# Token embedding, span merging, RWKV mixing and product-key memory attention layer

A Trainium2 kernel in raw Bass, and a series of changes to it. Each change is traced through the code, then its result is given.

After a setup phase that builds constants, gathers embeddings and merges spans, every engine runs the same sequence of windows over 128 batch items. Window t overlaps the front of item t + 1, the tail of item t, one dense unit w = t − 4 in 32 chunks, and the attention of item t − 8. Four of the eight heads are computed densely by the tensor, scalar and vector engines from `combo` and `table`; the other four gather rows from HBM into `picks` on the Pool queue, and the tensor engine sums them. The sync engine moves `rows_d`, `kv_d`, `h1_d`, `xn_d` and the chunk data between HBM and SBUF. In the windows, ordering between engines and DMAs is by explicit semaphores whose thresholds are mostly computed from t, w and c.

## The inputs

The reference program's inputs, by name, type and shape:

~~~text
x: int32 [128, 128]
L0_tok_spans0: int32 [1024, 4]
L0_tok_spans1: int32 [1024, 4]
L0_tok_spans2: int32 [1024, 4]
L0_tok_emb_table: float32 [8000, 192]
L0_tok_w_down: float32 [192, 64]
L0_tok_b_down: float32 [64]
L0_tok_wc1: float32 [64, 256]
L0_tok_bc1: float32 [256]
L0_tok_wc2: float32 [256, 64]
L0_tok_bc2: float32 [64]
L0_attn_time_w: float32 [512]
L0_attn_time_mix_k: float32 [1, 1, 64]
L0_attn_time_mix_v: float32 [1, 1, 64]
L0_attn_time_mix_r: float32 [1, 1, 64]
L0_attn_Wk: float32 [64, 64]
L0_attn_Wv: float32 [64, 64]
L0_attn_Wr: float32 [64, 64]
L0_attn_Wo: float32 [64, 64]
L0_ffn_Wq_pk: float32 [64, 512]
L0_ffn_pk_keys: float32 [2, 64, 8, 32]
L0_ffn_Wq: float32 [64, 512]
L0_ffn_keys_table: float32 [32768, 64]
L0_ffn_values_table: float32 [32768, 64]
L0_ffn_Wo: float32 [512, 64]
~~~

## The kernel

This version passes the check below. Parts that the changes do not touch are left out, as marked.

~~~python
from contextlib import ExitStack
import concourse.bass as bass
from concourse import mybir
import numpy as np
F32 = mybir.dt.float32
BF16 = mybir.dt.bfloat16
I32 = mybir.dt.int32
U32 = mybir.dt.uint32
U16 = mybir.dt.uint16
ALU = mybir.AluOpType
ACT = mybir.ActivationFunctionType
AX = mybir.AxisListType
P = 128
B, T, C = 128, 128, 64
N_TOK = B * T
VOCAB, D_EMB = 8000, 192
N_SPAN, SPAN, ROUNDS = 1024, 4, 3
PAD = -100.0
EPS = 1e-5
HEADS, KEYS, TOPK = 8, 64, 16
NUM_KV = KEYS * KEYS
D_KEY = 32
TIME_LEN = 512
NEG = -3.0e38
MASKED = -1.0e30
BLOCK = 4
BT = BLOCK * T
DENSE, PICKED = 4, 4
UNITS = (B // BLOCK) * DENSE
CI, CJ = 16, 8
NI, NJ = KEYS // CI, KEYS // CJ
CHUNKS = NI * NJ
SLOTS = 2 * CHUNKS
HALF = CHUNKS // 2
SIDE0_ROWS, SIDE1_ROWS = 4 * CI, 4 * CJ
ROWS = SIDE0_ROWS + SIDE1_ROWS
SIDE_ROWS = 4 * KEYS
LOAD_HALF = 16 * (NI + NJ // 2 + 1)
TABLES = 16 * (DENSE * 2 * NJ * NI + 2 * PICKED)
CODE = 32
GROUP = P // TOPK
TILES = T // GROUP
GATHERS = PICKED * TILES
FOLDS = ((25, 25), (12, 13), (6, 7), (3, 4), (2, 2), (1, 1))
XOR_SLOTS = (14, 15, 17, 18, 19, 20, 21, 22)
TREE = 9
STAIR_STEPS = 11
NEWTON = 3
def gather_slot(n):
    return 39 + n // 2 if n < 6 else 36 + n
RUNS = [TOPK // (a + 1) for a in range(TOPK)]
STARTS = [sum(RUNS[:a]) for a in range(TOPK)]
PAIRS = sum(RUNS)
def wait(eng, sem, value):
    if isinstance(value, int) and value <= 0:
        return
    eng.wait_ge(sem, value)
def tower(nc, x, spans0, spans1, spans2, emb_table, w_down, b_down, wc1, bc1, wc2, bc2,
          time_w, mix_k, mix_v, mix_r, Wk, Wv, Wr, Wo, Wq_pk, pk_keys, Wq, keys_table,
          values_table, Wo_ffn, out):
    ctx = ExitStack()
    with ctx:
        def sb(name, shape, dt):
            return ctx.enter_context(nc.sbuf_tensor(name, shape, dt))
        def pb(name):
            return ctx.enter_context(nc.psum_tensor(name, [P, 512], F32))
        def sem(name):
            return ctx.enter_context(nc.semaphore(name))
        def dram(name, shape, dt):
            return nc.dram_tensor(name, shape, dt, kind="Internal").ap()
        buf_d = dram("buf_d", (N_TOK, C), F32)
        tgt_d = dram("tgt_d", (ROUNDS, N_SPAN), F32)
        tw_d = dram("tw_d", (2, T), F32)
        tab_d = dram("tab_d", (DENSE, P, CHUNKS, P), F32)
        pick_d = [dram(f"pick_d{g}", (NUM_KV, P), F32) for g in range(PICKED)]
        rows_d = dram("rows_d", (UNITS, 2 * SIDE_ROWS, BT), BF16)
        kv_d = dram("kv_d", (B // BLOCK * HEADS, P, BT), F32)
        h1_d = dram("h1_d", (B, T, C), F32)
        xn_d = dram("xn_d", (B, C, T), F32)
# ... lines 80 to 84 left out
        combo = scratch_s[:, 0:8192].bitcast(BF16).rearrange("p (c t) -> p c t", c=CHUNKS)
        picks = scratch_s[:, 8192:16384].rearrange("p (g n d) -> p g n d", g=PICKED, n=TILES)
        table = table_s[:, :].rearrange("p (c d) -> p c d", c=CHUNKS)
        hot = hot_s[:, :].bitcast(U16).rearrange("p (s h i a) -> p s h i a", s=2, h=DENSE, i=KEYS)
        parts = parts_s[:, :].bitcast(BF16)
# ... lines 90 to 99 left out
        junk = scratch_s[:, 7168:7168 + 1024]
        src_t = scratch_s[:, 8192:8192 + 2048].rearrange("p (g s d) -> p g s d", g=8, s=SPAN)
        mean_t = scratch_s[:, 10240:10240 + 512].rearrange("p (g d) -> p g d", g=8)
        hidT = scratch_s[:, 11776:11776 + 2048].rearrange("p (m n) -> p m n", m=2)
        comp_t = scratch_s[:, 13824:13824 + 512].rearrange("p (g d) -> p g d", g=8)
        tgt_row = hot_s[:, 0:ROUNDS * N_SPAN].rearrange("p (r n) -> p r n", r=ROUNDS)
        later = hot_s[:, 3072:3072 + 1024]
        id_f = sb("id_f", [P, P], F32)
        id_b = sb("id_b", [P, P], BF16)
        flip = scratch_s[:, 14336:14336 + P]
        triT = sb("triT", [P, P], F32)
        toepT = sb("toepT", [P, P], F32)
        toep_raw = scratch_s[:, 14464:14464 + P]
        toep_mid = scratch_s[:, 14592:14592 + P]
        causal = sb("causal", [P, P], F32)
        sel_s = sb("sel_s", [ROWS, P], BF16)
        sel_d = sb("sel_d", [ROWS, P], BF16)
        key_code = sb("key_code", [P, KEYS, TOPK], U16)
        pair_no = sb("pair_no", [P, PAIRS, TOPK], U16)
        rank_no = sb("rank_no", [P, TOPK], U16)
        pick_t = sb("pick_t", [P, GROUP], F32)
        pick_n = sb("pick_n", [P, TILES], F32)
        pick_p = sb("pick_p", [P, GROUP], F32)
        fence_t = sb("fence_t", [P, 4], F32)
        order_p = sb("order_p", [P, PICKED + 1], F32)
        wd1 = scratch_s[:, 14720:14720 + C]
        wd2 = scratch_s[:, 14784:14784 + C]
        wc1_t = scratch_s[:, 14848:14848 + 256]
        wc2_t = scratch_s[:, 15104:15104 + 128].rearrange("p (m n) -> p m n", m=2)
        ones_r = scratch_s[:, 15232:15232 + P]
        bc2_t = scratch_s[:, 15360:15360 + C]
        pkq = table_s[:, 0:512]
        keys_t = table_s[:, 512:1024]
        pkqT = table_s[:, 1024:1280].rearrange("p (k c) -> p k c", k=4)
        keysT = table_s[:, 1280:1536].rearrange("p (k c) -> p k c", k=4)
        rowbufs = [table_s[:, 0:4096], scratch_s[:, 8192:8192 + 4096]]
        w_mix = sb("w_mix", [P, 3 * C], F32)
        mixes = sb("mixes", [P, 4], F32)
        wo_a = sb("wo_a", [C, C], F32)
        pk_m = sb("pk_m", [C, 2 * HEADS * KEYS], F32)
        wq_t = sb("wq_t", [C, HEADS * C], F32)
        wo_f = sb("wo_f", [P, HEADS, C], F32)
        ids_i = scratch_s[:, 15424:15424 + P].bitcast(I32)
        ids_f = scratch_s[:, 15552:15552 + P]
        ids_n = scratch_s[:, 15680:15680 + P]
        ids_u = scratch_s[:, 15808:15808 + P].bitcast(U32)
        sp_i = scratch_s[:, 15936:15936 + 96].bitcast(I32).rearrange("p (r m s) -> p r m s", r=ROUNDS, m=8)
        sp_f = scratch_s[:, 16032:16032 + 96].rearrange("p (r m s) -> p r m s", r=ROUNDS, m=8)
        sp_n = scratch_s[:, 16128:16128 + 96].rearrange("p (r m s) -> p r m s", r=ROUNDS, m=8)
# ... lines 149 to 155 left out
        E = sb("E", [P, 2, BT], F32)
        W = sb("W", [P, 4, BT], F32)
# ... lines 158 to 205 left out
        spread = sb("spread", [P, 2 * PICKED, GROUP, TOPK], F32)
        gidx = sb("gidx", [P, 2, GATHERS], U32)
        gweight = sb("gweight", [P, 2, GATHERS, GROUP], F32)
        kv_c = sb("kv_c", [P, HEADS, T], F32)
# ... lines 210 to 219 left out
        PS = pb("ps_s")
        PD = [pb("ps_d0"), pb("ps_d1")]
        PO = pb("ps_o")
        XA = pb("ps_a")
        XC = pb("ps_c")
        XO = pb("ps_x")
        GO = pb("ps_g")
        PG = [PS, GO]
        XAb = XA[:, :].bitcast(BF16)
        names = """loads_w loads_p loads_q loads_x loads_sp emb_in0 emb_in1 emb_in2 emb_in3 emb_tr
        emb_c1 emb_c2 emb_mm emb_out consts ids_ok sp_ok span_ok tw_w tw_in tgt_w
        tgt_in dup_ok buf_w src_in0 src_in1 masked summed mean_ok mean_tr mean_c hid_mm hid_ok comp_mm
        comp_ok scat_ok prep_step pk_tr pk_c pk_step pk_ok mix_ok toep_tr toep_c toep_mm toep_ok pick_c
        tab_w combo_in0 combo_in1 scores_ready test_ready exp_ready weights_ready pv_done kv_ready kv_w
        h0_in norm_step ve_ok lnv_ok guess_ok newton rstd_ok xn2_ok xn2_tr xxT_ok kvr_mm kclip_ok
        er_ok k_ok kv_ok scan_mm den_step rwkv_ok rw_tr rwT_ok proj_mm h1_ok xn_ok xn_tr xnT_ok h1_w xn_w
        sim_mm sim_ok topk_step up_ok cand_ok pair_ok rep_ok stair_step gap_ok
        count_step eexp_ok code_step z_ok rz_ok weight_ok lnz0_ok zinv_ok shift_step
        shifted_ok high_ok resid_ok mid_ok low_ok hot_ok tree_step
        pair_eq pair_mul fold_step spread_ok relay_mm gidx_ok gweight_ok order_ok gmm gkv_ok gkv_w
        rows_tr rows_c rows_w c_in q_mm q_ok
        att_mm vo_mm vo_ok masked_ok nmax_ok aexp_ok rsum_ok att_ok att_tr attT_ok o_mm res_ok out_w
        fence_v""".split()
        names += [f"pick{g}_in{hf}" for g in range(PICKED) for hf in range(2)]
        S = {n: sem(n) for n in names}
        block = ctx.enter_context(nc.Block())
# ... lines 246 to 249 left out
        def _(sp):
# ... lines 251 to 274 left out
            sp.dma_start(tw_d[0:1, :], time_w[None, TIME_LEN - T:]).then_inc(S["tw_w"], 16)
            sp.wait_ge(S["consts"], 17)
            sp.dma_start(tw_d[1:2, :], junk[0:1, 0:T]).then_inc(S["tw_w"], 16)
            sp.wait_ge(S["tw_w"], 32)
            tw_rows = bass.AP(tensor=tw_d.tensor, offset=0, ap=[[1, P], [1, P]])
            sp.dma_start(toep_raw, tw_rows).then_inc(S["tw_in"], 16)
            sp.wait_ge(S["sp_ok"], 1)
# ... lines 282 to 285 left out
                sp.dma_start(tgt_row[:, r], tgt_d[r:r + 1, :].to_broadcast([P, N_SPAN])).then_inc(
                    S["tgt_in"], 16)
            def order_tables(lo, hi):
                with sp.Fori(lo, hi) as h:
                    for kv, tab in enumerate((keys_v, vals_v)):
                        for j in range(CJ):
                            for i2 in range(NI):
                                sp.dma_start(
                                    tab_d[h, j * CI:(j + 1) * CI].rearrange(
                                        "i (g i2) d -> i g i2 d", i2=NI)[:, :, i2, kv * C:(kv + 1) * C],
                                    tab[h, j, :, :, i2, :]).then_inc(S["tab_w"], 16)
            for g in range(PICKED):
                for kv, tab in enumerate((keys_table, values_table)):
                    sp.dma_start(pick_d[g][:, kv * C:(kv + 1) * C],
                                 tab[(DENSE + g) * NUM_KV:(DENSE + g + 1) * NUM_KV, :]).then_inc(S["tab_w"], 16)
            order_tables(0, DENSE)
            for hf in range(2):
                sp.wait_ge(S["emb_out"], (P // 8) * (hf + 1))
                sp.dma_start(buf_d.rearrange("(p j) d -> p (j d)", p=P)[:, hf * 4096:(hf + 1) * 4096],
                             rowbufs[hf]).then_inc(S["buf_w"], 16)
            def snap(value):
                return value if isinstance(value, int) else sp.snap(value)
            def load_half(u, head, k, done, rows):
                wait(sp, S["pv_done"], done)
                sp.dma_start(table[:, k * HALF:(k + 1) * HALF], tab_d[head, :, k * HALF:(k + 1) * HALF, :]).then_inc(
                    S[f"combo_in{k}"], 16)
                if k == 0:
                    sp.wait_ge(S["rows_w"], rows)
                for g in range(NI):
                    src = rows_d[u, g * SIDE0_ROWS:(g + 1) * SIDE0_ROWS, :]
                    dst = combo[0:SIDE0_ROWS].rearrange("p (gj gi) t -> p gj gi t", gi=NI)[
                        :, k * (NJ // 2):(k + 1) * (NJ // 2), g, :]
                    sp.dma_start(dst, src[:, None, :].to_broadcast([SIDE0_ROWS, NJ // 2, BT])).then_inc(
                        S[f"combo_in{k}"], 16)
                for g in range(k * (NJ // 2), (k + 1) * (NJ // 2)):
                    src = rows_d[u, SIDE_ROWS + g * SIDE1_ROWS:SIDE_ROWS + (g + 1) * SIDE1_ROWS, :]
                    sp.dma_start(combo[SIDE0_ROWS:ROWS, g * NI:(g + 1) * NI, :],
                                 src[:, None, :].to_broadcast([SIDE1_ROWS, NI, BT])).then_inc(
                        S[f"combo_in{k}"], 16)
            def store_unit(u):
                at = snap(u // DENSE * HEADS + u % DENSE)
                sp.wait_ge(S["kv_ready"], u + 1)
                sp.dma_start(kv_d[bass.ds(at, 1)].rearrange("a p t -> (a p) t"), kv_out[:, :]).then_inc(S["kv_w"], 16)
            def window(t, par, F, Tl, Gp, Bb, Cc, first=False, opening=False, last=False):
                b, w, c = t + 1, t - 4, t - 8
                tb, tq = snap(t // BLOCK), snap(t % BLOCK)
                head, after = tq, snap((t + 1) % BLOCK)
                if F and isinstance(b, int) and b == 0:
                    sp.wait_ge(S["scat_ok"], ROUNDS * 8 * 16)
                    sp.dma_start(h0[:, :], buf_d[0:T, :]).then_inc(S["h0_in"], 16)
                if Bb and not opening:
                    store_unit(w - 1)
                if Bb:
                    load_half(w, head, 1, CHUNKS * w, 16 * t if Tl else 16 * B)
                if Cc:
                    for stored in ("h1_w", "xn_w", "gkv_w"):
                        sp.wait_ge(S[stored], 16 * (c + 1))
                    sp.dma_start(h1_c[:, :], h1_d[bass.ds(c, 1)].rearrange("a t c -> (a t) c")).then_inc(S["c_in"], 16)
                    sp.dma_start(xnT_c[:, :], xn_d[bass.ds(c, 1)].rearrange("a c t -> (a c) t")).then_inc(S["c_in"], 16)
                    sp.wait_ge(S["kv_w"], 16 * w if Bb else 16 * UNITS)
                    sp.dma_start(kv_c[:, :, :], kv_d[bass.ds((tb - 2) * HEADS, HEADS), :, bass.ds(tq * T, T)].rearrange(
                        "h p t -> p h t")).then_inc(S["c_in"], 16)
                if F:
                    sp.wait_ge(S["h1_ok"], b + 1)
                    nb = snap((b + 1) % B)
                    sp.dma_start(h0[:, :], buf_d[bass.ds(nb * T, T), :]).then_inc(S["h0_in"], 16)
                    sp.dma_start(h1_d[bass.ds(b, 1)].rearrange("a t c -> (a t) c"), h1[:, :]).then_inc(S["h1_w"], 16)
                    sp.wait_ge(S["xnT_ok"], b + 1)
                    sp.dma_start(xn_d[bass.ds(b, 1)].rearrange("a c t -> (a c) t"), xnT[:, :]).then_inc(S["xn_w"], 16)
                if Gp:
                    gb, gq = snap((t - 1) // BLOCK * HEADS + DENSE), snap((t - 1) % BLOCK * T)
                    sp.wait_ge(S["gkv_ok"], t)
                    sp.dma_start(kv_d[bass.ds(gb, PICKED), :, bass.ds(gq, T)].rearrange(
                        "h p t -> p h t"), kv_g[:, :, :]).then_inc(S["gkv_w"], 16)
                if Tl:
                    sp.wait_ge(S["rows_c"], 2 * (t + 1))
                    dst = rows_d[bass.ds(tb * DENSE, DENSE), :, bass.ds(tq * T, T)].rearrange(
                        "h (k p) t -> p (h k) t", p=P)
                    sp.dma_start(dst, rowsT.rearrange("p (k t) -> p k t", t=T)).then_inc(S["rows_w"], 16)
                if (Bb and not last) or first:
                    if first:
                        sp.wait_ge(S["tab_w"], TABLES)
                        sp.wait_ge(S["pk_ok"], 2)
                    load_half(w + 1, after, 0, CHUNKS * w + HALF if Bb else 0, 16 * t + 16 if Tl else 16 * B)
                if Cc:
                    sp.wait_ge(S["res_ok"], 2 * c + 2)
                    sp.dma_start(out[bass.ds(c, 1)].rearrange("a t c -> (a t) c"), res[:, :]).then_inc(S["out_w"], 16)
                if last:
                    store_unit(w)
            run_windows(sp, window)
            sp.wait_ge(S["out_w"], 16 * B)
            sp.wait_ge(S["kv_w"], 16 * UNITS)
            sp.wait_ge(S["gkv_w"], 16 * B)
            sp.wait_ge(S["tab_w"], TABLES)
            sp.wait_ge(S["rows_w"], 16 * B)
            sp.wait_ge(S["h1_w"], 16 * B)
            sp.wait_ge(S["xn_w"], 16 * B)
        @block.gpsimd
        def _(pool):
            g = nc.gpsimd
            cs = S["consts"]
            g.memset(id_f[:, :], 0.0).then_inc(cs, 1)
            g.memset(id_b[:, :], 0.0).then_inc(cs, 1)
# ... lines 389 to 392 left out
            g.memset(sel_d[:, :], 0.0).then_inc(cs, 1)
            g.memset(order_p[:, :], 0.0).then_inc(cs, 1)
            g.memset(junk[:, 0:T], 0.0).then_inc(cs, 1)
            g.memset(ones_r, 1.0).then_inc(cs, 1)
            g.memset(xxT[:, :], 0.0).then_inc(cs, 1)
            for n, m in enumerate((eT2[C:C + 1], meanT[C:C + 1])):
                pool.wait_ge(cs, 11 + n)
                g.memset(m, 1.0).then_inc(cs, 1)
            pool.wait_ge(cs, 13)
            g.iota(key_code[:, :, :], [[CODE, KEYS], [0, TOPK]], base=0, channel_multiplier=0,
                   allow_small_or_imprecise_dtypes=True).then_inc(cs, 1)
# ... lines 404 to 407 left out
            g.iota(later, [[1, N_SPAN]], base=0, channel_multiplier=-8,
                   allow_small_or_imprecise_dtypes=True).then_inc(cs, 1)
            pool.wait_ge(cs, 17)
            for m, base, step, op, fill in ((id_f[:, :], 0, -1, ALU.not_equal, 1.0),
                                            (id_b[:, :], 0, -1, ALU.not_equal, 1.0),
# ... lines 413 to 420 left out
            for m, s0, s1 in ((sel_s, (0, CI, 2 * CI), (SIDE0_ROWS, SIDE0_ROWS + CJ, SIDE0_ROWS + 2 * CJ)),
                              (sel_d, (3 * CI,), (SIDE0_ROWS + 3 * CJ,))):
                v = m[:, :].rearrange("r (j i) -> r j i", i=CI)
                for base, pat in [(s, [[0, CJ], [-1, CI]]) for s in s0] + [(s, [[-1, CJ], [0, CI]]) for s in s1]:
                    pool.wait_ge(cs, n)
                    g.affine_select(out=v, in_=v, pattern=pat, compare_op=ALU.not_equal, fill=1.0,
                                    base=-base, channel_multiplier=1).then_inc(cs, 1)
                    n += 1
            pool.wait_ge(S["ids_ok"], 1)
            for n in range(P // 4):
                wait(pool, S["emb_tr"], n - 3)
                for j in range(4):
                    g.indirect_dma_start(emb_t[:, n % 4, j, :], None, emb_table,
                                         bass.IndirectOffsetOnAxis(ids_u[:, 4 * n + j:4 * n + j + 1], 0)).then_inc(
                        S[f"emb_in{n % 4}"], 16)
            pool.wait_ge(S["buf_w"], 32)
            pool.wait_ge(S["span_ok"], 1)
            for r in range(ROUNDS):
                if r:
                    pool.wait_ge(S["scat_ok"], 128 * r)
                    pool.wait_ge(S["summed"], 4 * r)
                for m in range(8):
                    for s in range(SPAN):
                        g.indirect_dma_start(src_t[:, m, s, :], None, buf_d,
                                             bass.IndirectOffsetOnAxis(sp_u[:, r, m, s:s + 1], 0)).then_inc(
                            S[f"src_in{m // 4}"], 16)
                pool.wait_ge(S["dup_ok"], 1)
                for hf in range(2):
                    pool.wait_ge(S[f"src_in{hf}"], 16 * 16 * (r + 1))
                for m in range(8):
                    if m % 4 == 0:
                        pool.wait_ge(S["comp_ok"], 2 * r + m // 4 + 1)
                    g.indirect_dma_start(buf_d, bass.IndirectOffsetOnAxis(tg_u[:, r, m:m + 1], 0),
                                         comp_t[:, m, :], None, bounds_check=N_TOK - 1,
                                         oob_is_err=False).then_inc(S["scat_ok"], 16)
            pool.wait_ge(S["tab_w"], TABLES)
            def window(t, par, F, Tl, Gp, Bb, Cc, first=False, opening=False, last=False):
                if not Tl:
                    return
                pool.wait_ge(S["gidx_ok"], t + 1)
                for h in range(PICKED):
                    wait(pool, S["order_ok"], PICKED * (t - 1) + h + 1)
                    wait(pool, S["gmm"], PICKED * (t - 1) + h + 1)
                    g.tensor_tensor(order_p[:, h:h + 1], order_p[:, PICKED:], order_p[:, PICKED:], ALU.add).then_inc(S["order_ok"], 1)
                    for n in range(TILES):
                        at = h * TILES + n
                        g.indirect_dma_start(picks[:, h, n, :], None, pick_d[h],
                                             bass.IndirectOffsetOnAxis(gidx[:, par, at:at + 1], 0)).then_inc(
                            S[f"pick{h}_in{n // 8}"], 16)
            run_windows(pool, window)
        @block.tensor
        def _(pe):
            mm, tr = nc.tensor.matmul, nc.tensor.transpose
            def fence(column):
                mm(column, id_b[:, :], id_b[:, 0:1], start=True, stop=True)
            pe.wait_ge(S["consts"], 30)
            pe.wait_ge(S["loads_w"], 48)
            pe.wait_ge(S["loads_q"], 18 * 16)
            for k in range(4):
                tr(PG[0][:, k * C:(k + 1) * C], pkq[0:C, k * P:(k + 1) * P], id_f[0:C, 0:C])
                last = tr(PG[1][:, k * C:(k + 1) * C], keys_t[0:C, k * P:(k + 1) * P], id_f[0:C, 0:C])
            last.then_inc(S["pk_tr"], 1)
            pe.wait_ge(S["pk_c"], 2)
            for n in range(2 * HEADS):
                wait(pe, S["pk_step"], n)
                k, r = n // 4, (n % 4) * D_KEY
                last = mm(PD[n // HEADS][0:C, (n % HEADS) * KEYS:(n % HEADS + 1) * KEYS],
                          pkqT[r:r + D_KEY, k, :], keysT[r:r + D_KEY, k, :], start=True, stop=True)
                last.then_inc(S["pk_step"], 1)
            pe.wait_ge(S["tw_in"], 16)
            tr(PO[:, 0:P], toep_raw, id_f[:, :]).then_inc(S["toep_tr"], 1)
            pe.wait_ge(S["toep_c"], 1)
            mm(PO[:, P:2 * P], toep_mid, flip, start=True, stop=True).then_inc(S["toep_mm"], 1)
            with pe.Fori(0, P // 16) as i:
                for k in range(4):
                    n = 4 * i + k
                    pe.wait_ge(S[f"emb_in{k}"], 64 * (i + 1))
                    for j in range(4):
                        tr(PS[:, j * P:(j + 1) * P], emb_t[:, k, j, 0:P], id_f[:, :])
                        last = tr(PD[0][0:C, j * P:(j + 1) * P], emb_t[:, k, j, P:D_EMB], id_f[:, :])
# ... lines 501 to 512 left out
            for n in range(2 * ROUNDS):
                hf, first = n % 2, 4 * (n % 2)
                pe.wait_ge(S["mean_ok"], n + 1)
                for m in range(4):
                    last = tr((XA, XC)[hf][0:C, m * P:(m + 1) * P], mean_t[:, first + m, :], id_f[:, :])
                last.then_inc(S["mean_tr"], 1)
                pe.wait_ge(S["mean_c"], n + 1)
# ... lines 520 to 523 left out
                wait(pe, S["comp_ok"], n)
                for m in range(first, first + 4):
                    o = XO[:, m * C:(m + 1) * C]
                    for k in range(2):
# ... lines 528 to 532 left out
            def chunk_scores(c, w):
                if c % HALF == 0:
                    pe.wait_ge(S[f"combo_in{c // HALF}"], LOAD_HALF * (w + 1))
                wait(pe, S["exp_ready"], CHUNKS * w + c)
                mm(PS[:, :], sel_s[:, :], combo[0:ROWS, c, :], start=True, stop=True).then_inc(S["scores_ready"], 1)
            def chunk_test(c, w):
                wait(pe, S["weights_ready"], CHUNKS * w + c - 1)
                mm(PD[c % 2][:, :], sel_d[:, :], combo[0:ROWS, c, :], start=True, stop=True).then_inc(
                    S["test_ready"], 1)
            def chunk_sum(c, w):
                w, c = (w, c) if c >= 0 else (w - 1, c + CHUNKS)
                if c == 0:
                    wait(pe, S["kv_ready"], w)
                pe.wait_ge(S["weights_ready"], CHUNKS * w + c + 1)
                mm(PO[:, :], table[:, c, :], W[:, c % 4, :], start=c == 0, stop=c == CHUNKS - 1).then_inc(
                    S["pv_done"], 1)
            def gathered(s, t, b, par):
                for n in range(GATHERS):
                    if gather_slot(n) != (s if t is b else s + SLOTS):
                        continue
                    h, at = n // TILES, n % TILES
                    if n == 0:
                        pe.wait_ge(S["gweight_ok"], b + 1)
                        wait(pe, S["gkv_ok"], b)
                    if at % 8 == 0:
                        pe.wait_ge(S[f"pick{h}_in{at // 8}"], 128 * (b + 1))
                        fence(GO[:, n * GROUP:n * GROUP + 1])
                    ins = mm(GO[:, n * GROUP:(n + 1) * GROUP], picks[:, h, at, :], gweight[:, par, n, :],
                             start=True, stop=True)
                    if at == TILES - 1:
                        ins.then_inc(S["gmm"], 1)
            def front(s, b):
                if s == 7:
# ... lines 566 to 622 left out
            def attend(s, c, Tl):
                for hg, base in ((0, 30), (1, 46)):
                    n = 2 * c + hg
                    if s == base:
                        if hg == 0:
                            pe.wait_ge(S["c_in"], 48 * (c + 1))
                            if Tl:
                                pe.wait_ge(S["gweight_ok"], c + 9)
# ... lines 631 to 636 left out
                    if s == base + 2:
                        pe.wait_ge(S["q_ok"], n + 1)
                        wait(pe, S["vo_ok"], n)
                        wait(pe, S["res_ok"], n)
                        fence(XC[:, 0:1])
                        for h in range(4):
# ... lines 643 to 655 left out
                    if s == base + 16:
# ... lines 657 to 662 left out
                        last.then_inc(S["o_mm"], 1)
            def window(t, par, F, Tl, Gp, Bb, Cc, first=False, opening=False, last=False):
                w = t - 4
                for s in range(SLOTS):
                    c = s // 2
                    if Bb and s % 2 == 0:
                        chunk_test(c, w)
                        if c == 3:
                            chunk_sum(0, w)
                        if c != 2 and (c > 2 or not opening):
                            chunk_sum(c - 2, w)
                    if Bb and s % 2 == 1:
                        if c < CHUNKS - 1:
                            chunk_scores(c + 1, w)
                        elif not last:
                            chunk_scores(0, w + 1)
                    if Gp:
                        gathered(s, t, t - 1, 1 - par)
                    if F:
                        front(s, t + 1)
                    if Tl:
                        tail(s, t, F)
                        gathered(s, t, t, par)
                    if Cc:
                        attend(s, t - 8, Tl)
                if first:
                    chunk_scores(0, w + 1)
                if last:
                    chunk_sum(CHUNKS - 2, w)
                    chunk_sum(CHUNKS - 1, w)
            run_windows(pe, window)
        @block.scalar
        def _(act):
# ... lines 696 to 706 left out
            for hf in range(2):
                with act.Fori(0, P // 32) as i:
                    for k in range(4):
# ... lines 710 to 712 left out
                        act.wait_ge(S["emb_mm"], n + P // 8 * hf + 1)
                        a(rowbufs[hf][:, bass.ds(n * 4 * C, 4 * C)], XA[:, 0:4 * C], ACT.Copy).then_inc(
                            S["emb_out"], 1)
            for n in range(2 * ROUNDS):
# ... lines 717 to 724 left out
            def chunk_exp(c, w):
                act.wait_ge(S["scores_ready"], CHUNKS * w + c + 1)
                wait(act, S["weights_ready"], CHUNKS * w + c - 1)
                a(E[:, c % 2, :], PS[:, :], ACT.Exp).then_inc(S["exp_ready"], 1)
            def unit_out(u):
                act.wait_ge(S["pv_done"], CHUNKS * (u + 1))
                wait(act, S["kv_w"], 16 * u)
                a(kv_out[:, :], PO[:, :], ACT.Copy).then_inc(S["kv_ready"], 1)
            def gather_out(t):
                act.wait_ge(S["gmm"], PICKED * t)
                wait(act, S["gkv_w"], 16 * (t - 1))
                a(kv_g[:, :, :], GO[:, :].rearrange("p (h t) -> p h t", h=PICKED), ACT.Copy).then_inc(S["gkv_ok"], 1)
            def root(n):
                a(lnv[:, :], vareps[:, :], ACT.Ln).then_inc(S["lnv_ok"], 1)
                act.wait_ge(S["lnv_ok"], n + 1)
                a(guess[:, :], lnv[:, :], ACT.Exp, scale=-0.5).then_inc(S["guess_ok"], 1)
            def front(s, b):
# ... lines 742 to 758 left out
                if s == 33:
                    act.wait_ge(S["xn_tr"], b + 1)
                    wait(act, S["xn_w"], 16 * b)
                    a(xnT[:, :], XA[0:C, 0:P], ACT.Copy).then_inc(S["xnT_ok"], 1)
                for side, at in ((0, 35), (1, 37)):
# ... lines 764 to 775 left out
            def tail(s, t):
# ... lines 777 to 794 left out
                if s in (41, 43):
                    n = (s - 41) // 2
                    act.wait_ge(S["rows_tr"], 2 * t + n + 1)
                    if n == 0:
                        wait(act, S["rows_w"], 16 * t)
                    a(rowsT[:, n * 1024:(n + 1) * 1024], XAb[:, :], ACT.Copy).then_inc(S["rows_c"], 1)
            def attend(s, c):
                for hg, base in ((0, 30), (1, 46)):
# ... lines 803 to 820 left out
                    if s == base + 14:
                        act.wait_ge(S["att_tr"], n + 1)
                        a(attT[:, :, :], XC[:, :].rearrange("p (h t) -> p h t", h=4), ACT.Copy).then_inc(
                            S["attT_ok"], 1)
            def window(t, par, F, Tl, Gp, Bb, Cc, first=False, opening=False, last=False):
                w = t - 4
                for s in range(SLOTS):
                    if Bb and s % 2 == 0:
                        chunk_exp(s // 2, w)
                    if Bb and s == 3 and not opening:
                        unit_out(w - 1)
                    if Gp and s == 36:
                        gather_out(t)
                    if F:
                        front(s, t + 1)
                    if Tl:
                        tail(s, t)
                    if Cc:
                        attend(s, t - 8)
                if last:
                    unit_out(w)
            run_windows(act, window)
        @block.vector
        def _(dve):
# ... lines 845 to 847 left out
            def fence(chain):
                v.tensor_copy(fence_t[:, chain:chain + 1], fence_t[:, 3:4])
            prep_n = [0]
            def step(ins):
                prep_n[0] += 1
                ins.then_inc(S["prep_step"], 1)
                dve.wait_ge(S["prep_step"], prep_n[0])
            def from_end(f, n, size):
                step(v.tensor_scalar(n, f, 0.0, float(size), ALU.is_lt, ALU.mult))
                step(v.tensor_tensor(f, f, n, ALU.add))
# ... lines 858 to 878 left out
            v.tensor_copy(sp_u[:, :, :, :], sp_f[:, :, :, :]).then_inc(S["span_ok"], 1)
            dve.wait_ge(S["consts"], 30)
            grid = id_f[:, :].rearrange("p (n a) -> p n a", n=TILES)
            v.tensor_reduce(pick_t[:, :], grid.rearrange("p n a -> p a n"), AX.X, ALU.add).then_inc(S["pick_c"], 1)
# ... lines 883 to 922 left out
            def chunk_mask(c, w):
                dve.wait_ge(S["exp_ready"], CHUNKS * w + c + 1)
                dve.wait_ge(S["test_ready"], CHUNKS * w + c + 1)
                wait(dve, S["pv_done"], CHUNKS * w + c - 3)
                v.scalar_tensor_tensor(W[:, c % 4, :], PD[c % 2][:, :], float(TOPK), E[:, c % 2, :],
                                       op0=ALU.is_lt, op1=ALU.mult).then_inc(S["weights_ready"], 1)
            def newton(k, n):
                if k == 0:
                    dve.wait_ge(S["guess_ok"], n + 1)
                    v.tensor_scalar(newt[:, 0:1], vareps[:, :], guess[:, :], guess[:, :], ALU.mult,
                                    ALU.mult).then_inc(S["newton"], 1)
                if k == 1:
                    dve.wait_ge(S["newton"], 2 * n + 1)
                    v.tensor_scalar(newt[:, 1:2], newt[:, 0:1], -0.5, 1.5, ALU.mult, ALU.add).then_inc(
                        S["newton"], 1)
                if k == 2:
                    dve.wait_ge(S["newton"], 2 * n + 2)
                    v.tensor_scalar(rstd[:, :], newt[:, 1:2], guess[:, :], None, ALU.mult).then_inc(S["rstd_ok"], 1)
# ... lines 941 to 963 left out
            def front(s, b):
# ... lines 965 to 997 left out
                if s == 23:
                    dve.wait_ge(S["proj_mm"], b + 1)
                    wait(dve, S["h1_w"], 16 * b)
                    v.tensor_tensor(h1[:, :], h0[:, :], XA[:, 448:512], ALU.add).then_inc(S["h1_ok"], 1)
                if s == 24:
# ... lines 1003 to 1080 left out
            def tail(s, t, par):
# ... lines 1082 to 1156 left out
                if s in (17, 20):
                    dve.wait_ge(S["high_ok"] if s == 17 else S["mid_ok"], 2 * (t + 1))
                    for side, pt in enumerate((parts0, parts1)):
                        x_ = resid[:, side].rearrange("p h (g i) -> p h g i", i=(CI, CJ)[side])
# ... lines 1161 to 1197 left out
                if s == 16:
                    dve.wait_ge(S["relay_mm"], t + 1)
                    wait(dve, S["gmm"], PICKED * (t - 1))
                    v.tensor_copy(gidx[:, par, :], XC[:, 0:GATHERS]).then_inc(S["gidx_ok"], 1)
                    v.tensor_tensor(gweight[:, par], XC[:, GATHERS:2 * GATHERS, None].to_broadcast(
                        [P, GATHERS, GROUP]), pick_p[:, None, :].to_broadcast([P, GATHERS, GROUP]),
                                    ALU.mult).then_inc(S["gweight_ok"], 1)
            def attend(s, c):
                for hg, base in ((0, 30), (1, 46)):
# ... lines 1207 to 1220 left out
                    if s == base + 17:
# ... lines 1222 to 1224 left out
                        else:
                            dve.wait_ge(S["res_ok"], n)
                        v.tensor_tensor(res[:, :], (h1_c, res)[hg][:, :], XO[:, 256:256 + C], ALU.add).then_inc(
                            S["res_ok"], 1)
            def window(t, par, F, Tl, Gp, Bb, Cc, first=False, opening=False, last=False):
                w = t - 4
                for s in range(SLOTS):
                    if Bb and s % 2 == 0:
                        chunk_mask(s // 2, w)
                    if F:
                        front(s, t + 1)
                    if Tl:
                        tail(s, t, par)
                    if Cc:
                        attend(s, t - 8)
            run_windows(dve, window)
def run_windows(eng, window):
    window(-1, 1, True, False, False, False, False)
    window(0, 0, True, True, False, False, False)
    for t in (1, 2):
        window(t, t % 2, True, True, True, False, False)
    window(3, 1, True, True, True, False, False, first=True)
    window(4, 0, True, True, True, True, False, opening=True)
    for t in (5, 6, 7):
        window(t, t % 2, True, True, True, True, False)
    window(8, 0, True, True, True, True, True)
    with eng.Fori(4, B // 2 - 1) as i:
        window(2 * i + 1, 1, True, True, True, True, True)
        window(2 * i + 2, 0, True, True, True, True, True)
    window(B - 1, 1, False, True, True, True, True)
    window(B, 0, False, False, True, True, True)
    with eng.Fori(B + 1, B + 3) as t:
        window(t, 0, False, False, False, True, True)
    window(B + 3, 1, False, False, False, True, True, last=True)
    with eng.Fori(B + 4, B + 8) as t:
        window(t, 0, False, False, False, False, True)
_INS = ["x", "L0_tok_spans0", "L0_tok_spans1", "L0_tok_spans2", "L0_tok_emb_table", "L0_tok_w_down",
# ... lines 1262 to 1265 left out
def kernel(**inputs):
    import concourse.bacc as bacc
    from concourse.bass_utils import run_bass_kernel_spmd
    arrays = {f"in_{n}": np.ascontiguousarray(inputs[n]) for n in _INS}
    nc = bacc.Bacc("TRN2", target_bir_lowering=False, num_devices=1)
    args = [nc.dram_tensor(f"in_{n}", arrays[f"in_{n}"].shape, mybir.dt.from_np(arrays[f"in_{n}"].dtype),
                           kind="ExternalInput").ap() for n in _INS]
    out = nc.dram_tensor("out_h", (B, T, C), F32, kind="ExternalOutput").ap()
    tower(nc, *args, out)
    r = run_bass_kernel_spmd(nc, [arrays], core_ids=[0])
    return r.results[0]["out_h"]
~~~

## The check

Each version is built for the chip and then run in the instruction-level simulator with its race detector on. The run must end, and the outputs must be finite and agree with the reference within bounds. A version can fail by a data race (a PSUM bank conflict among them), a semaphore race, a deadlock, NaN or inf, wrong values, a read of memory that it has not written, or a refusal by the build. The simulator fills memory that was never written with NaN and refuses most reads of bytes that still belong to an earlier tile.

## Change 1, to the kernel above

~~~diff
--- before.py
+++ after.py
@@ -322,6 +322,8 @@
                     sp.dma_start(combo[SIDE0_ROWS:ROWS, g * NI:(g + 1) * NI, :],
                                  src[:, None, :].to_broadcast([SIDE1_ROWS, NI, BT])).then_inc(
                         S[f"combo_in{k}"], 16)
+                sp.dma_start(table[:, k * HALF:(k + 1) * HALF], tab_d[head, :, k * HALF:(k + 1) * HALF, :]).then_inc(
+                    S[f"combo_in{k}"], 16)
             def store_unit(u):
                 at = snap(u // DENSE * HEADS + u % DENSE)
                 sp.wait_ge(S["kv_ready"], u + 1)
@@ -338,13 +340,16 @@
                 if Bb:
                     load_half(w, head, 1, CHUNKS * w, 16 * t if Tl else 16 * B)
                 if Cc:
-                    for stored in ("h1_w", "xn_w", "gkv_w"):
-                        sp.wait_ge(S[stored], 16 * (c + 1))
+                    before, dense, gathered = snap(2 * c), snap(16 * w) if Bb else 16 * UNITS, snap(16 * (c + 1))
+                    wait(sp, S["res_ok"], before)
+                    sp.wait_ge(S["kv_w"], dense)
+                    sp.wait_ge(S["gkv_w"], gathered)
+                    sp.dma_start(kv_c[:, :, :], kv_d[bass.ds((tb - 2) * HEADS, HEADS), :, bass.ds(tq * T, T)].rearrange(
+                        "h p t -> p h t")).then_inc(S["c_in"], 16)
+                    sp.wait_ge(S["h1_w"], 16 * (c + 1))
+                    sp.wait_ge(S["xn_w"], 16 * (c + 1))
                     sp.dma_start(h1_c[:, :], h1_d[bass.ds(c, 1)].rearrange("a t c -> (a t) c")).then_inc(S["c_in"], 16)
                     sp.dma_start(xnT_c[:, :], xn_d[bass.ds(c, 1)].rearrange("a c t -> (a c) t")).then_inc(S["c_in"], 16)
-                    sp.wait_ge(S["kv_w"], 16 * w if Bb else 16 * UNITS)
-                    sp.dma_start(kv_c[:, :, :], kv_d[bass.ds((tb - 2) * HEADS, HEADS), :, bass.ds(tq * T, T)].rearrange(
-                        "h p t -> p h t")).then_inc(S["c_in"], 16)
                 if F:
                     sp.wait_ge(S["h1_ok"], b + 1)
                     nb = snap((b + 1) % B)
~~~

The change adds a second `table` copy at the end of `load_half`, also counted on `combo_in{k}`, and issues the `kv_c` load first in `Cc`, behind waits on `res_ok`, `kv_w` and `gkv_w`. Two things are to be checked: whether `LOAD_HALF` equals what one `load_half` call adds to `combo_in{k}`, and whether `kv_c` is overwritten only after the previous `attend` has read it.

In the version it starts from, one `load_half` call issues one `table` copy, `NI` = 4 copies and `NJ // 2` = 4 copies. These nine add 144 to `combo_in{k}`, which is `LOAD_HALF`. The appended copy makes it 160, while `chunk_scores` still waits for `LOAD_HALF * (w + 1)`; 144 can then be reached with a `combo` copy outstanding.

The `kv_c` load waits for `res_ok` at `2 * c`, the two `res` additions of each item before c, so this place is guarded.

What decides lies inside the first call, in window 3. It issues the copy into `table[:, 0:HALF]`, waits on `rows_w`, which counts stores to `rows_d`, issues eight `combo` copies and writes the same range again. No wait on `combo_in0` stands between. The Trainium skill's DMA page says that a shared queue or engine does not order two DMAs' writes; only the completion semaphore does. The `table` writes race once the tenth copy is issued, whereas the short count first harms a later read. Both copies carry equal bytes, so that pair alone spares a chip; the miscount does not.

Verdict: it fails with a data race.

Result: the version failed with a data race.

~~~text
RaceCondition: Single-core race (core 0)
WRITE(table_s) without proper synchronization with prior op WRITE(table_s) that updates combo_in0 to 16, but this WRITE only waited on combo_in0 >= 0. Both are SDMA packets (numbered per (queue, engine) ring, over the whole run, in the order their producers registered them): prior is packets on HWDGE queue of SP (qSPDynamicHW) engines 0,1,2,3,4,5,6,7,8,9,10,11,12,13,14,15 (#327 on engine 0); current is packets on HWDGE queue of SP (qSPDynamicHW) engines 0,1,2,3,4,5,6,7,8,9,10,11,12,13,14,15 (#336 on engine 0): same ring (engine 0), but no packet from #327 up to (not including) #336 carries DMB [cut]
[cut]
~~~

## Change 2, to the kernel above

~~~diff
--- before.py
+++ after.py
@@ -457,16 +457,19 @@
             def window(t, par, F, Tl, Gp, Bb, Cc, first=False, opening=False, last=False):
                 if not Tl:
                     return
+                def snap(value):
+                    return value if isinstance(value, int) else pool.snap(value)
+                free = snap(PICKED * (t - 1) + 1)
                 pool.wait_ge(S["gidx_ok"], t + 1)
                 for h in range(PICKED):
-                    wait(pool, S["order_ok"], PICKED * (t - 1) + h + 1)
-                    wait(pool, S["gmm"], PICKED * (t - 1) + h + 1)
-                    g.tensor_tensor(order_p[:, h:h + 1], order_p[:, PICKED:], order_p[:, PICKED:], ALU.add).then_inc(S["order_ok"], 1)
+                    wait(pool, S["gmm"], free)
+                    free = snap(PICKED * (t - 1) + h + 2)
                     for n in range(TILES):
                         at = h * TILES + n
                         g.indirect_dma_start(picks[:, h, n, :], None, pick_d[h],
                                              bass.IndirectOffsetOnAxis(gidx[:, par, at:at + 1], 0)).then_inc(
                             S[f"pick{h}_in{n // 8}"], 16)
+                wait(pool, S["gmm"], free)
             run_windows(pool, window)
         @block.tensor
         def _(pe):
~~~

The change removes the `order_p` addition and its `order_ok` wait from the gather loop, computes each `gmm` threshold one step ahead, and adds a `gmm` wait closing each window. Two things are to be checked: whether each gather into `picks` starts only after the matmuls reading that head's previous contents, and whether the closing `gmm` threshold can be reached from gathers already issued.

`gathered` attaches `gmm` to the matmul with `at == TILES - 1`, so each head adds one and a batch adds `PICKED` = 4. The Trainium skill's TensorE page states that matmuls complete in program order, so the increment also covers the head's fifteen earlier tiles. `free` starts at 4(t − 1) + 1 and becomes 4(t − 1) + h + 2 after head h's wait. Head h therefore waits for 4(t − 1) + h + 1, which is head h of batch t − 1. At t = 0 the values are −3 to 0 and `wait` returns. The removed addition touched `order_p` only, so no guard of `picks` goes with it.

After h = 3, `free` is 4t + 1, head 0 of batch t. All 64 gathers of the window are issued by then, and 8 × 16 = 128 increments per `pick0_in` semaphore give the tensor engine its `128 * (b + 1)`. Its other waits there, `gweight_ok` and `gkv_ok`, are raised by the vector and scalar engines; `gkv_ok` at t needs batch t − 1, gathered one window earlier. The closing wait is therefore reached.

Verdict: it passes the check.

Result: the version passed the check.

## Change 3, to the kernel above

~~~diff
--- before.py
+++ after.py
@@ -307,10 +307,7 @@
                 return value if isinstance(value, int) else sp.snap(value)
             def load_half(u, head, k, done, rows):
                 wait(sp, S["pv_done"], done)
-                sp.dma_start(table[:, k * HALF:(k + 1) * HALF], tab_d[head, :, k * HALF:(k + 1) * HALF, :]).then_inc(
-                    S[f"combo_in{k}"], 16)
-                if k == 0:
-                    sp.wait_ge(S["rows_w"], rows)
+                sp.wait_ge(S["rows_w"], rows)
                 for g in range(NI):
                     src = rows_d[u, g * SIDE0_ROWS:(g + 1) * SIDE0_ROWS, :]
                     dst = combo[0:SIDE0_ROWS].rearrange("p (gj gi) t -> p gj gi t", gi=NI)[
@@ -322,9 +319,11 @@
                     sp.dma_start(combo[SIDE0_ROWS:ROWS, g * NI:(g + 1) * NI, :],
                                  src[:, None, :].to_broadcast([SIDE1_ROWS, NI, BT])).then_inc(
                         S[f"combo_in{k}"], 16)
+                sp.dma_start(table[:, k * HALF:(k + 1) * HALF], tab_d[head, :, k * HALF:(k + 1) * HALF, :]).then_inc(
+                    S[f"combo_in{k}"], 16)
             def store_unit(u):
+                sp.wait_ge(S["kv_ready"], u + 1)
                 at = snap(u // DENSE * HEADS + u % DENSE)
-                sp.wait_ge(S["kv_ready"], u + 1)
                 sp.dma_start(kv_d[bass.ds(at, 1)].rearrange("a p t -> (a p) t"), kv_out[:, :]).then_inc(S["kv_w"], 16)
             def window(t, par, F, Tl, Gp, Bb, Cc, first=False, opening=False, last=False):
                 b, w, c = t + 1, t - 4, t - 8
@@ -338,13 +337,15 @@
                 if Bb:
                     load_half(w, head, 1, CHUNKS * w, 16 * t if Tl else 16 * B)
                 if Cc:
-                    for stored in ("h1_w", "xn_w", "gkv_w"):
-                        sp.wait_ge(S[stored], 16 * (c + 1))
+                    wait(sp, S["res_ok"], 2 * c)
+                    sp.wait_ge(S["kv_w"], 16 * w if Bb else 16 * UNITS)
+                    sp.wait_ge(S["gkv_w"], 16 * (c + 1))
+                    sp.dma_start(kv_c[:, :, :], kv_d[bass.ds((tb - 2) * HEADS, HEADS), :, bass.ds(tq * T, T)].rearrange(
+                        "h p t -> p h t")).then_inc(S["c_in"], 16)
+                    sp.wait_ge(S["h1_w"], 16 * (c + 1))
+                    sp.wait_ge(S["xn_w"], 16 * (c + 1))
                     sp.dma_start(h1_c[:, :], h1_d[bass.ds(c, 1)].rearrange("a t c -> (a t) c")).then_inc(S["c_in"], 16)
                     sp.dma_start(xnT_c[:, :], xn_d[bass.ds(c, 1)].rearrange("a c t -> (a c) t")).then_inc(S["c_in"], 16)
-                    sp.wait_ge(S["kv_w"], 16 * w if Bb else 16 * UNITS)
-                    sp.dma_start(kv_c[:, :, :], kv_d[bass.ds((tb - 2) * HEADS, HEADS), :, bass.ds(tq * T, T)].rearrange(
-                        "h p t -> p h t")).then_inc(S["c_in"], 16)
                 if F:
                     sp.wait_ge(S["h1_ok"], b + 1)
                     nb = snap((b + 1) % B)
~~~

The change moves the `table` copy to the end of `load_half`, waits on `rows_w` for both halves, waits on `kv_ready` before the snap in `store_unit`, and loads `kv_c` first in `Cc`. Two things are to be checked: whether the `rows_w` value awaited for the second half is reachable from stores already issued, and whether the new waits cover `kv_c`'s earlier readers and the `kv_d` rows it loads.

Each window with `Tl` issues one `rows_d` store that adds 16 to `rows_w`. The second half's call in window t asks for `16 * t`, the stores of windows 0 to t − 1, or `16 * B` once `Tl` is false. The preceding window's first-half call on the same engine already waited for that value, in window 3 for 64, so the wait cannot block. It also covers unit w = t − 4, whose block was stored by window w + 3 = t − 1. The `table` copy stays behind the `pv_done` wait, and the call still issues nine copies, 144 on `combo_in{k}`.

`res_ok` is raised by the two `res` additions that close an `attend`, one per head group. Waiting for `2 * c` puts the `kv_c` load behind both groups of item c − 1; at c = 0 nothing precedes. `kv_w` at 16w means dense units 0 to c + 3 are stored, and item c's block ends at unit 4(c // 4) + 3, no later. `gkv_w` at 16(c + 1) covers its gathered heads. The tensor engine awaits all three loads through `48 * (c + 1)`, so their order is free.

Verdict: it passes the check.

Result: the version passed the check.

## Change 4, to the kernel above

~~~diff
--- before.py
+++ after.py
@@ -41,6 +41,8 @@
 GROUP = P // TOPK
 TILES = T // GROUP
 GATHERS = PICKED * TILES
+LUMP = 8
+GROUPS = GATHERS // LUMP
 FOLDS = ((25, 25), (12, 13), (6, 7), (3, 4), (2, 2), (1, 1))
 XOR_SLOTS = (14, 15, 17, 18, 19, 20, 21, 22)
 TREE = 9
@@ -121,7 +123,7 @@
         pick_n = sb("pick_n", [P, TILES], F32)
         pick_p = sb("pick_p", [P, GROUP], F32)
         fence_t = sb("fence_t", [P, 4], F32)
-        order_p = sb("order_p", [P, PICKED + 1], F32)
+        order_p = sb("order_p", [P, GROUPS + 1], F32)
         wd1 = scratch_s[:, 14720:14720 + C]
         wd2 = scratch_s[:, 14784:14784 + C]
         wc1_t = scratch_s[:, 14848:14848 + 256]
@@ -458,11 +460,17 @@
                 if not Tl:
                     return
                 pool.wait_ge(S["gidx_ok"], t + 1)
-                for h in range(PICKED):
-                    wait(pool, S["order_ok"], PICKED * (t - 1) + h + 1)
-                    wait(pool, S["gmm"], PICKED * (t - 1) + h + 1)
-                    g.tensor_tensor(order_p[:, h:h + 1], order_p[:, PICKED:], order_p[:, PICKED:], ALU.add).then_inc(S["order_ok"], 1)
-                    for n in range(TILES):
+                for q in range(GROUPS):
+                    h, first = q // (GROUPS // PICKED), q % (GROUPS // PICKED) * LUMP
+                    if q:
+                        hb, nb = (q * LUMP - 1) // TILES, (q * LUMP - 1) % TILES
+                        pool.wait_ge(S[f"pick{hb}_in{nb // 8}"], 128 * t + 16 * (nb % 8 + 1))
+                    wait(pool, S["order_ok"], GROUPS * (t - 1) + q + 1)
+                    if first == 0:
+                        wait(pool, S["gmm"], PICKED * (t - 1) + h + 1)
+                    g.tensor_tensor(order_p[:, q:q + 1], order_p[:, GROUPS:], order_p[:, GROUPS:], ALU.add).then_inc(
+                        S["order_ok"], 1)
+                    for n in range(first, first + LUMP):
                         at = h * TILES + n
                         g.indirect_dma_start(picks[:, h, n, :], None, pick_d[h],
                                              bass.IndirectOffsetOnAxis(gidx[:, par, at:at + 1], 0)).then_inc(
~~~

The change splits each window's gathers into `GROUPS` lumps of `LUMP`, each lump after the first waiting on the preceding lump's `pick{hb}_in`, with one `order_p` addition per lump. Two things are to be checked: whether each awaited `pick{hb}_in` value means exactly that the preceding lump has landed, and whether the `order_ok` and `gmm` thresholds match the new count and still protect `order_p` and `picks`.

`GROUPS` is 64 / 8 = 8. For lump q, `q * LUMP - 1` is the last gather of lump q − 1: q = 1 gives head 0 and nb = 7, q = 2 gives head 0 and nb = 15. In every case nb % 8 is 7, so the awaited value is 128t + 128. Each `pick{h}_in{n // 8}` belongs to one lump and receives 8 × 16 = 128 per window, so 128(t + 1) is its full total. The Trainium skill's DMA page says that only the full increment means that the data landed, and here the total is full. Those gathers are already issued, so the wait ends.

There are now eight additions per window. `order_ok` at 8(t − 1) + q + 1 is addition q of window t − 1, the previous writer of column q; at t = 0 the values are −7 to 0 and are skipped. Both inputs are column 8, which the memset fills and no addition writes, and `order_p` has nine columns. `gmm` still rises four per batch. Lump 2h waits for 4(t − 1) + h + 1, and lump 2h + 1 is issued behind it, so both halves of the head in `picks` are protected.

Verdict: it passes the check.

Result: the version passed the check.
